# A change to a kernel

A Trainium2 kernel in raw Bass. Each change is traced through the code before it is run; then its result is given, and at the end why.

## The inputs

The reference program's inputs, by name, type and shape:

~~~text
x: float32 [64, 64, 256]
ctx_2048: float32 [64, 64, 256]
L0_attn_wq: float32 [256, 256]
L0_attn_wk: float32 [256, 256]
L0_attn_wv: float32 [256, 256]
L0_attn_wo: float32 [256, 256]
L0_attn_g: float32 [256]
L0_xattn_W_qkv: float32 [768, 256]
L0_xattn_W_o: float32 [256, 256]
L0_xattn_beta_q: float32 []
L0_xattn_beta_k: float32 []
L0_xattn_gate: float32 []
L0_xattn_log_tau: float32 []
L0_ffn_gate_w: float32 [16, 256]
L0_ffn_gate_b: float32 [16]
L0_ffn_w1_shared: float32 [256, 176]
L0_ffn_w2_shared: float32 [176, 256]
L0_ffn_w3_shared: float32 [256, 176]
L0_ffn_w1_routed: float32 [16, 256, 176]
L0_ffn_w2_routed: float32 [16, 176, 256]
L0_ffn_w3_routed: float32 [16, 256, 176]
~~~

## The kernel

This version passes the check below. Parts that the changes do not touch are left out, as marked.

~~~python
import numpy as np
import concourse.bass as bass
import concourse.mybir as mybir
from concourse.alu_op_type import AluOpType as ALU
from contextlib import ExitStack
F32 = mybir.dt.float32
R32 = mybir.dt.float32r
I32 = mybir.dt.int32
U32 = mybir.dt.uint32
BF16 = mybir.dt.bfloat16
ACT = mybir.ActivationFunctionType
AX = mybir.AxisListType
P = 128
B, L, D = 64, 64, 256
TOK = B * L
H, DH = 16, 16
STRIDE = WIN = 8
DC = D // P
GRP = TOK // (P * WIN)
SHARE = 0.55
LN_EPS, RMS_EPS = 1e-5, 1e-6
GT = 4
GTOK = GT * P
NG = TOK // GTOK
NCTX = 64
NE, TOPK, HID = 16, 4, 176
HC = HID // 2
CLIP = 54
DROP = NCTX - CLIP + 1
SLOTS = TOK + P
ROW, ID = 288, D + NE
N_PAD = NE * P
N_ROWS = NE * SLOTS + N_PAD
N_OUT = TOK + P + N_PAD
N_TILES = TOK * TOPK // P + NE - 1
STEPS_M = TOK // P
LAST = 3
NROW, NX1, NX3, NBACK = 3, 3, 5, 4
# ... lines 39 to 44 stand in the diff
            eng.sem_inc(flow.sem, flow.lead * flow.per)
class Flow:
    def __init__(self, sem, per=1, lead=1):
        self.sem, self.per, self.lead = sem, per, lead
    def sig(self, ins):
        ins.then_inc(self.sem, 1)
    def wait(self, eng, n, j=None):
        v = (n + self.lead) * self.per + (self.per if j is None else j)
        if not (isinstance(v, int) and v <= self.lead * self.per):
            eng.wait_ge(self.sem, v)
def attention_phase(nc, t, prefetch):
    ctx = ExitStack()
    with ctx:
        def sb(name, shape, dt=F32):
            return ctx.enter_context(nc.sbuf_tensor(name, shape, dt))
        def pb(name, shape):
            return ctx.enter_context(nc.psum_tensor(name, shape, F32))
        sems = []
        def sem(name):
            sems.append(nc.alloc_semaphore(name))
            return sems[-1]
        ctx.callback(nc.all_engine_barrier)
        ctx.callback(nc.clear_and_free_semaphores, sems)
        flows = []
        def flow(name, per=1, lead=1):
            flows.append(Flow(sem(name), per, lead))
            return flows[-1]
        XB = WIN
        w_raw = sb("w_raw", [P, 4, DC, D])
        w_neg = sb("w_neg", [P, DC, D])
        wq_f = sb("wq_f", [P, DC, D])
        wqk, wq_lo = sb("wqk", [P, DC, 2 * D], R32), sb("wq_lo", [P, DC, D], R32)
        wv_t, wo_t = sb("wv_t", [P, DC, D], R32), sb("wo_t", [P, DC, D])
        g_col = sb("g_col", [P, DC])
        ident = sb("ident", [P, P])
        ones = sb("ones", [P, P])
        bias_t = sb("bias_t", [P, WIN, H])
        wsum = sb("wsum", [P, 4])
        wscale = sb("wscale", [P, 4])
        whalf = sb("whalf", [P, 4])
        wnhalf = sb("wnhalf", [P, 4])
        qk_scale = sb("qk_scale", [P, 1])
        vo_scale = sb("vo_scale", [P, 1])
        power = sb("power", [P, 2])
        x_in = sb("x_in", [P, XB, D])
        stats = sb("stats", [P, 2, 6])
        mv = sb("mv", [P, WIN, 2])
        rs = sb("rs", [P, WIN, 4])
        rq = sb("rq", [P, WIN, 1])
        xh = sb("xh", [P, 2, D])
        u = sb("u", [P, WIN, D])
        qk = sb("qk", [P, 2, WIN, 2, D])
        v_sb = sb("v_sb", [P, 2, WIN, D])
        prod = sb("prod", [P, 2, WIN, D])
        sraw = sb("sraw", [P, 2, WIN, H])
        nm, rs1 = sb("nm", [P, WIN, 1]), sb("rs1", [P, WIN, 1])
        xt_hi, xt_lo = sb("xt_hi", [P, 2, DC, P], R32), sb("xt_lo", [P, 2, DC, P], R32)
        xt_f, ot = sb("xt_f", [P, 2, DC, P]), sb("ot", [P, 2, DC, P])
        sc = sb("sc", [P, WIN, H])
        mx = sb("mx", [P, H])
        pr = sb("pr", [P, 2, WIN, H])
        den = sb("den", [P, H])
        rden = sb("rden", [P, H])
        pv = sb("pv", [P, 2, WIN, D])
        ps_t = pb("ps_t", [P, 512])
        ps_qk = pb("ps_qk", [P, 512])
        ps_v = pb("ps_v", [P, 512])
        ps_o = pb("ps_o", [P, 512])
        ps_p = pb("ps_p", [P, 512])
        s_const = sem("s_const")
        s_settled = sem("s_settled")
        s_wraw = sem("s_wraw")
        s_init = sem("s_init")
        s_wsum = sem("s_wsum")
        s_wtot = sem("s_wtot")
        s_wq = sem("s_wq")
        s_pool0 = sem("s_pool0")
        s_x = [sem(f"s_x{k}") for k in range(XB)]
        f_st = [flow(f"f_st{k}", 16) for k in range(WIN)]
        f_stat, f_rstd, f_xh = flow("f_stat", 4), flow("f_rstd"), flow("f_xh")
        f_rq = flow("f_rq", 2)
        f_u, f_tr, f_hi, f_lo = flow("f_u"), flow("f_tr"), flow("f_hi", 2), flow("f_lo")
        f_pqk, f_qk, f_v, f_nm = flow("f_pqk"), flow("f_qk"), flow("f_v"), flow("f_nm", 2)
        f_prod_g = flow("f_prod_g")
        f_prod, f_sm, f_exp = flow("f_prod", 2), flow("f_sm", 3), flow("f_exp")
        f_pn, f_pv, f_o = flow("f_pn", 3), flow("f_pv"), flow("f_o")
        f_ot, f_p, f_x1 = flow("f_ot"), flow("f_p"), flow("f_x1")
# ... lines 132 to 463 left out
class CrossInputs:
    LOADS = 17
    ZEROS = 3
    def __init__(self, sb, sem, place):
# ... lines 468 to 474 left out
        self.ids, self.pad_row = sb("ids", [P, NG, GT], I32), sb("pad_row", [P, ROW])
# ... lines 476 to 482 left out
        pairs.append((self.gb[:, :], t["gb"].unsqueeze(0).to_broadcast([P, NE])))
        pairs += [(self.scal[:, k:k + 1], t[n].to_broadcast([P, 1])) for k, n in enumerate(("beta_q", "beta_k", "gate", "log_tau"))]
        pairs += [(self.tri[:, :], t["tri"]), (self.ident[:, :], t["ident"]), (self.base[:, :], t["bases"]),
                  (self.iota[:, :], t["number"][0:1, 0:NE].to_broadcast([P, NE])),
                  (self.ids[:, :, :], t["ids"]), (self.pad_row[:, :], t["pads"][0:P, :])]
        assert len(pairs) == self.LOADS
        for tile, source in pairs:
            eng.dma_start(tile, source).then_inc(self.s_w, 16)
        for n in range(2):
            eng.dma_start(self.ct[:, n, :, :], t["ctx_t"][n, :, :, :]).then_inc(self.s_ct[n], 16)
        eng.dma_start(t["xs"][NE * SLOTS:N_ROWS, :], t["pads"][P:P + N_PAD, :]).then_inc(self.s_pad, 16)
        eng.dma_start(t["out"][TOK:TOK + P, :], t["pads"][0:P, 0:D]).then_inc(self.s_pad, 16)
        eng.dma_start(t["out"][TOK + P:N_OUT, :], t["pads"][P:P + N_PAD, 0:D]).then_inc(self.s_pad, 16)
def cross_phase(nc, t, keep):
    ctx = ExitStack()
    with ctx:
        def sb(name, shape, dt=F32):
            return ctx.enter_context(nc.sbuf_tensor(name, shape, dt))
        sems = []
        def sem(name):
            sems.append(nc.alloc_semaphore(name))
            return sems[-1]
        ctx.callback(nc.all_engine_barrier)
        ctx.callback(nc.clear_and_free_semaphores, sems)
        flows = []
        def flow(name, per=1, lead=1):
            flows.append(Flow(sem(name), per, lead))
            return flows[-1]
        R = [ctx.enter_context(nc.psum_tensor(f"bank{k}", [P, 512], F32)) for k in range(8)]
        pre = keep["pre"]
        wq, wo, gw, w1s, w3s, w2s, gb, scal, tri, ident, ct = (
            pre.wq, pre.wo, pre.gw, pre.w1s, pre.w3s, pre.w2s, pre.gb, pre.scal, pre.tri, pre.ident, pre.ct)
        base, iota, s_w, s_pad, s_ct = pre.base, pre.iota, pre.s_w, pre.s_pad, pre.s_ct
        cf = sb("cf", [P, 8])
        gb_half = sb("gb_half", [P, NE])
        tri_b, ones_b = sb("tri_b", [P, P], BF16), sb("ones_b", [P, P], BF16)
        power = sb("powerb", [P, GT])
        place = keep["w13_hi"][:, :, :, :].bitcast(F32).rearrange("p c e h -> p (c e h)")
        late = keep["w2"][:, 0, :, :, :].bitcast(F32).rearrange("p c e d -> p (c e d)")
        G = GT * D
        x1 = place[:, 0:3 * G].rearrange("p (g t d) -> p g t d", g=NX1, t=GT)
        bp = place[:, 3 * G:5 * G].rearrange("p (g t d) -> p g t d", g=2, t=GT)
        xt2, at_ = (place[:, k * G:(k + 2) * G].rearrange("p (g c n) -> p g c n", g=2, c=DC) for k in (7, 9))
        xt3 = late[:, 0:NX3 * G].rearrange("p (g c n) -> p g c n", g=NX3, c=DC)
        x2 = late[:, NX3 * G:(NX3 + 2) * G].rearrange("p (g t d) -> p g t d", g=2, t=GT)
        xh2 = late[:, (NX3 + 2) * G:(NX3 + 3) * G].rearrange("p (t d) -> p t d", t=GT)
        rows = sb("rows", [P, NROW, GT, ROW])
        x2_back = sb("x2_back", [P, NBACK, 2, D])
        st = sb("st", [P, 2, GT, 6])
        mv = sb("mvb", [P, 2, GT, 2])
        ve = sb("ve", [P, 2, GT])
        rstd = sb("rstd", [P, 2, GT])
        nm = sb("nmb", [P, 2, GT])
        mx = sb("mxb", [P, GT])
        neg = sb("neg", [P, GT, NCTX])
        neg2 = sb("neg2", [P, GT, NCTX])
        m8 = sb("m8", [P, GT, 8])
        n8 = sb("n8", [P, GT, 8])
        ex = sb("ex", [P, GT, NCTX])
        pr = sb("prb", [P, GT, NCTX])
        prt = sb("prt", [P, GT, P])
        den = sb("denb", [P, GT])
        rden = sb("rdenb", [P, GT])
        th = sb("th", [P, GT, NE])
        sg = sb("sg", [P, GT, NE])
        t8 = sb("t8", [P, GT, 8])
        i8 = sb("i8", [P, GT, 8], U32)
        ek = sb("ek", [P, GT, TOPK])
        oh = sb("oh", [P, GT, TOPK, NE])
        sel_b = sb("sel_b", [P, GT, NE], BF16)
        gsum, grec = sb("gsum", [P, GT]), sb("grec", [P, GT])
        where_ = sb("where", [P, GT, NE])
        tm = sb("tm", [P, GT, TOPK, NE])
        slot_f = sb("slot_f", [P, GT * TOPK])
        slot = sb("slot", [P, 2, GT * TOPK], I32)
        g1 = sb("g1", [HC, 2, 2 * P])
        hs = sb("hs", [HC, 2, 2 * P])
        s_settled, s_coef, s_init = (sem(n) for n in ("sb_settled", "sb_coef", "sb_init"))
        s_cb, s_pads = sem("sb_cb"), sem("sb_pads")
        s_x1 = [sem(f"sb_x1{k}") for k in range(NX1)]
        f_sx2 = [flow(f"fb_sx2{k}", 16) for k in range(2)]
        f_back = [flow(f"fb_back{k}", 16) for k in range(NBACK)]
        f_done = [flow(f"fb_done{k}", 16) for k in range(NBACK)]
        f_sc = [flow(f"fb_sc{k}", 16 * GT * TOPK, 0) for k in range(NROW)]
        f = {n: flow("fb_" + n, per) for n, per in dict(
            stA=9, rsA=1, nmA=1, xhA=1, at_mm=2, at_ev=2, tA=1, tA_ev=2, bp_mm=1, bp_ev=2,
            sc_mm=1, neg=2, top=12, ex=1, pm=4, pt=1, pt_ev=2, y=1, x2=1,
            stC=9, rsC=1, nmC=1, xhC=1, tC=1, tC_ev=2, lg=1, th=1, rt=20, rk=1, rk_in=1, rd=1,
            shh=1, g1=1, hs=1, ys=1, xf=1).items()}
        def settle(eng):
            eng.sem_inc(s_settled, 1)
        tile_table = TileTable(sb, sem)
        def quad(k):
            return R[k][:, :].rearrange("p (t d) -> p t d", t=2)
        def norm(tag, src, xh, in_ready, out_free):
            i = 0 if tag == "A" else 1
            fst, frs, fnm, fxh = f["st" + tag], f["rs" + tag], f["nm" + tag], f["xh" + tag]
            def stats(eng, n):
                in_ready(eng, n)
                fnm.wait(eng, n - 1)
                for k in range(GT):
                    fst.sig(nc.vector.bn_stats(st[:, i, k, :], src(n)[:, k, :]))
                fst.wait(eng, n, GT)
                fxh.wait(eng, n - 1)
                settle(eng)
                for k in range(GT):
                    fst.sig(nc.vector.bn_aggr(mv[:, i, k, :], st[:, i, k, :]))
                fst.wait(eng, n, 2 * GT)
                frs.wait(eng, n - 1)
                fst.sig(nc.vector.tensor_scalar(ve[:, i, :], mv[:, i, :, 1], LN_EPS, None, ALU.add))
            def root(eng, n):
                fst.wait(eng, n)
                fxh.wait(eng, n - 1)
                fnm.wait(eng, n - 1)
                frs.sig(nc.gpsimd.tensor_tensor(rstd[:, i, :], ve[:, i, :], power[:, :], ALU.pow))
            def shift(eng, n):
                frs.wait(eng, n)
                fxh.wait(eng, n - 1)
                fnm.sig(nc.vector.scalar_tensor_tensor(nm[:, i, :], mv[:, i, :, 0], -1.0, rstd[:, i, :], ALU.mult, ALU.mult))
            def apply(eng, n):
                fnm.wait(eng, n)
                out_free(eng, n)
                for k in range(GT):
                    last = nc.scalar.activation(xh(n)[:, k, :], src(n)[:, k, :], ACT.Identity,
                                                bias=nm[:, i, k:k + 1], scale=rstd[:, i, k:k + 1])
                fxh.sig(last)
            return stats, root, shift, apply
        def transpose_tiles(banks, src):
            for ch in range(DC):
                for k in range(GT):
                    last = nc.tensor.transpose(R[banks[ch]][:, k * P:(k + 1) * P], src[:, k, ch * P:(ch + 1) * P], ident[:, :])
            return last
        def xh2_free(eng, n):
            f["tA"].wait(eng, n - 1)
        def row_free(eng, n):
            if n >= NROW:
                f_sc[n % NROW].wait(eng, n // NROW - 1)
        stA, rsA, nmA, xhA = norm("A", lambda n: x1[:, n % NX1, :, :], lambda n: xh2[:, :, :],
                                  lambda eng, n: eng.wait_ge(s_x1[n % NX1], 16 * (n // NX1 + 1)), xh2_free)
        stC, rsC, nmC, xhC = norm("C", lambda n: x2[:, n % 2, :, :], lambda n: rows[:, n % NROW, :, 0:D],
                                  lambda eng, n: f["x2"].wait(eng, n), row_free)
        def at_mm(oc):
            def go(eng, n):
                eng.wait_ge(s_ct[n % 2], 16 * (n // 2 + 1))
                f["bp_ev"].wait(eng, n - 1)
                for jc in range(DC):
                    last = nc.tensor.matmul(R[oc][:, :], wq[:, jc, oc * P:(oc + 1) * P], ct[:, n % 2, jc, :],
                                            start=jc == 0, stop=jc == DC - 1)
                f["at_mm"].sig(last)
            return go
        def at_ev(eng, n):
            f["sc_mm"].wait(eng, n - 2)
            eng.wait_ge(s_coef, COEF)
            for oc in range(DC):
                f["at_mm"].wait(eng, n, oc + 1)
                f["at_ev"].sig(nc.scalar.activation(at_[:, n % 2, oc, :], R[oc][:, :], ACT.Identity, scale=cf[:, 7:8]))
        def t_a(eng, n):
            f["xhA"].wait(eng, n)
            f["tA_ev"].wait(eng, n - 1)
            if before_ta[n] >= 0:
                f["xf"].wait(eng, before_ta[n])
            f["tA"].sig(transpose_tiles((2, 3), xh2))
        def t_a_ev(eng, n):
            f["tA"].wait(eng, n)
            f["sc_mm"].wait(eng, n - 2)
            for ch in range(DC):
                f["tA_ev"].sig(nc.scalar.activation(xt2[:, n % 2, ch, :], R[2 + ch][:, :], ACT.Copy))
        def bp_mm(eng, n):
            f["at_ev"].wait(eng, n)
            for q in range(GT):
                for ic in range(DC):
                    last = nc.tensor.matmul(R[q // 2][:, (q % 2) * D:(q % 2 + 1) * D], ct[:, n % 2, ic, q * P:(q + 1) * P],
                                            wo[:, ic, :], start=ic == 0, stop=ic == DC - 1)
            f["bp_mm"].sig(last)
        def bp_ev(eng, n):
            f["bp_mm"].wait(eng, n)
            f["y"].wait(eng, n - 2)
            for k in range(2):
                f["bp_ev"].sig(nc.scalar.activation(bp[:, n % 2, 2 * k:2 * k + 2, :], quad(k), ACT.Copy))
        def sc_mm(eng, n):
            f["at_ev"].wait(eng, n)
            f["tA_ev"].wait(eng, n)
            f["x2"].wait(eng, n - 1)
            for q in range(GT):
                for b in range(2):
                    o = R[4][b * L:(b + 1) * L, q * NCTX:(q + 1) * NCTX]
                    cols = slice(q * P + b * L, q * P + (b + 1) * L)
                    for ch in range(DC):
                        last = nc.tensor.matmul(o, xt2[:, n % 2, ch, cols], at_[:, n % 2, ch, cols], start=ch == 0, stop=ch == DC - 1)
            f["sc_mm"].sig(last)
        def negs(eng, n):
            s_ = R[4][:, 0:GT * NCTX].rearrange("p (t n) -> p t n", t=GT)
            f["sc_mm"].wait(eng, n)
            f["neg"].wait(eng, n - 1)
            f["neg"].sig(nc.vector.tensor_reduce(mx[:, :], s_, AX.X, ALU.max))
            f["neg"].wait(eng, n, 1)
            f["ex"].wait(eng, n - 1)
            f["top"].wait(eng, n - 1)
            f["pm"].wait(eng, n - 1)
            f["neg"].sig(nc.vector.tensor_tensor(neg[:, :, :], mx[:, :].unsqueeze(2).to_broadcast([P, GT, NCTX]), s_, ALU.subtract))
        def expo(eng, n):
            f["neg"].wait(eng, n)
            f["pm"].wait(eng, n - 1)
            f["ex"].sig(nc.scalar.activation(ex[:, :, :], neg[:, :, :], ACT.Exp, scale=-1.0))
        def tops(eng, n):
            f["neg"].wait(eng, n)
            f["pm"].wait(eng, n - 1)
            settle(eng)
            for k in range(GT):
                f["top"].sig(nc.vector.max(m8[:, k, :], neg[:, k, :]))
            f["top"].wait(eng, n, GT)
            settle(eng)
            for k in range(GT):
                f["top"].sig(nc.vector.match_replace(neg2[:, k, :], m8[:, k, :], neg[:, k, :], -1.0))
            f["top"].wait(eng, n, 2 * GT)
            settle(eng)
            for k in range(GT):
                f["top"].sig(nc.vector.max(n8[:, k, :], neg2[:, k, :]))
        def masks(eng, n):
            f["top"].wait(eng, n)
# ... lines 703 to 728 left out
                last = nc.tensor.matmul(R[4 + k // 2][:, (k % 2) * D:(k % 2 + 1) * D], prt[:, k, :], bp[:, n % 2, k, :],
                                        start=True, stop=True)
            f["y"].sig(last)
        def x2_(eng, n):
            f["pm"].wait(eng, n)
            f["x2"].wait(eng, n - 1)
            f["rd"].sig(nc.vector.reciprocal(rden[:, :], den[:, :]))
            f["y"].wait(eng, n)
            f["rd"].wait(eng, n)
            f["xhC"].wait(eng, n - 2)
            f_sx2[n % 2].wait(eng, n // 2 - 1)
            for k in range(GT):
                last = nc.vector.scalar_tensor_tensor(x2[:, n % 2, k, :], R[4 + k // 2][:, (k % 2) * D:(k % 2 + 1) * D],
                                                      rden[:, k:k + 1], x1[:, n % NX1, k, :], ALU.mult, ALU.add)
            f["x2"].sig(last)
        def t_c(eng, n):
            f["xhC"].wait(eng, n)
            f["rt"].wait(eng, n - 1)
            f["tC"].sig(transpose_tiles((6, 7), rows[:, n % NROW, :, 0:D]))
        def t_c_ev(eng, n):
            f["tC"].wait(eng, n)
            f["shh"].wait(eng, 2 * (n - NX3) + 1)
            for ch in range(DC):
                f["tC_ev"].sig(nc.scalar.activation(xt3[:, n % NX3, ch, :], R[6 + ch][:, :], ACT.Copy))
        LG, RK, TOT = 0, GT * NE, 2 * GT * NE
        def lg_mm(eng, n):
            f["tC_ev"].wait(eng, n)
            for k in range(GT):
                for ch in range(DC):
                    last = nc.tensor.matmul(R[6][:, LG + k * NE:LG + (k + 1) * NE], xt3[:, n % NX3, ch, k * P:(k + 1) * P],
                                            gw[:, ch, :], start=ch == 0, stop=ch == DC - 1)
            f["lg"].sig(last)
        def th_(eng, n):
            f["lg"].wait(eng, n)
            f["rt"].wait(eng, n - 1)
            f["th"].sig(nc.scalar.activation(th[:, :, :], R[6][:, LG:LG + GT * NE].rearrange("p (t e) -> p t e", t=GT),
                                             ACT.Tanh, scale=0.5))
        RT_A = 14
        def linker(eng, n, c):
            def link(ins, wait=True):
                f["rt"].sig(ins)
                c[0] += 1
                if wait:
                    f["rt"].wait(eng, n, c[0])
            return link
        def choose(eng, n):
            v = nc.vector
            c = [0]
            link = linker(eng, n, c)
            f["th"].wait(eng, n)
            f["rt"].wait(eng, n - 1)
            f["rk"].wait(eng, n - 1)
            link(v.scalar_tensor_tensor(sg[:, :, :], th[:, :, :], 0.5, gb_half[:, :].unsqueeze(1).to_broadcast([P, GT, NE]),
                                        ALU.mult, ALU.add))
            settle(eng)
            for k in range(GT):
                link(v.max(t8[:, k, :], sg[:, k, :]), wait=k == GT - 1)
            settle(eng)
            for k in range(GT):
                link(v.max_index(i8[:, k, :], t8[:, k, :], sg[:, k, :]), wait=k == GT - 1)
            link(v.tensor_copy(ek[:, :, :], i8[:, :, 0:TOPK]))
            link(v.tensor_tensor(oh[:, :, :, :].rearrange("p t k e -> p (t k) e"),
                                 iota[:, :].unsqueeze(1).to_broadcast([P, GT * TOPK, NE]),
                                 ek[:, :, :].rearrange("p t k -> p (t k)").unsqueeze(2).to_broadcast([P, GT * TOPK, NE]), ALU.is_equal))
            with nc.allow_low_precision(reason="a sum of at most one 1 and zeros is exact"):
                f["rk_in"].sig(v.tensor_reduce(sel_b[:, :, :], oh[:, :, :, :].rearrange("p t k e -> p t e k"), AX.X, ALU.add))
            link(v.tensor_reduce(gsum[:, :], t8[:, :, 0:TOPK], AX.X, ALU.add))
            link(v.reciprocal(grec[:, :], gsum[:, :]))
            link(v.tensor_tensor(rows[:, n % NROW, :, D:D + NE], sg[:, :, :], grec[:, :].unsqueeze(2).to_broadcast([P, GT, NE]), ALU.mult),
                 wait=False)
            assert c[0] == RT_A, c[0]
        def spread(eng, n):
            v = nc.vector
            c = [RT_A]
            link = linker(eng, n, c)
            link(v.tensor_copy(rows[:, n % NROW, :, ID:ID + 1].bitcast(I32), pre.ids[:, n, :].unsqueeze(2)), wait=False)
            f["rk"].wait(eng, n)
            link(v.tensor_tensor(where_[:, :, :], R[6][:, RK:RK + GT * NE].rearrange("p (t e) -> p t e", t=GT),
                                 base[:, :].unsqueeze(1).to_broadcast([P, GT, NE]), ALU.add))
            link(v.tensor_tensor(base[:, :], base[:, :], R[6][:, TOT:TOT + NE], ALU.add), wait=False)
            link(v.tensor_tensor(tm[:, :, :, :], oh[:, :, :, :], where_[:, :, :].unsqueeze(2).to_broadcast([P, GT, TOPK, NE]), ALU.mult))
            link(v.tensor_reduce(slot_f[:, :], tm[:, :, :, :].rearrange("p t k e -> p (t k) e"), AX.X, ALU.add))
            if n >= 2:
                f_sc[(n - 2) % NROW].wait(eng, (n - 2) // NROW)
            link(v.tensor_copy(slot[:, n % 2, :], slot_f[:, :]), wait=False)
            assert c[0] == f["rt"].per, c[0]
        def rk_mm(eng, n):
            f["rk_in"].wait(eng, n)
            for k in range(GT):
                o = R[6][:, RK + k * NE:RK + (k + 1) * NE]
                nc.tensor.matmul(o, tri_b[:, :], sel_b[:, k, :], start=True, stop=k == 0)
                for j in range(k):
                    nc.tensor.matmul(o, ones_b[:, :], sel_b[:, j, :], start=False, stop=j == k - 1)
            for k in range(GT):
                last = nc.tensor.matmul(R[6][:, TOT:TOT + NE], ones_b[:, :], sel_b[:, k, :], start=k == 0, stop=k == GT - 1)
            f["rk"].sig(last)
        def scatter(part):
            def go(eng, n):
                if part == 0:
# ... lines 828 to 833 stand in the diff
        def pair_banks(h):
            return (2, 3) if h < LATE_HALF or h % 2 == 0 else (0, 1)
        def sh_mm(eng, h):
            n, cols = h // 2, slice((h % 2) * 2 * P, (h % 2 + 1) * 2 * P)
            a, b = pair_banks(h)
            f["tC_ev"].wait(eng, n)
            if h < LATE_HALF:
                f["xf"].wait(eng, h - 1)
            else:
                f["xf"].wait(eng, h - 2)
                f["bp_ev"].wait(eng, NG - 1)
            f["tA_ev"].wait(eng, sh_after_ta[h])
            for bank, w in ((a, w1s), (b, w3s)):
                for hc in range(2):
                    for ch in range(DC):
                        last = nc.tensor.matmul(R[bank][0:HC, hc * 2 * P:(hc + 1) * 2 * P], w[:, ch, hc * HC:(hc + 1) * HC],
                                                xt3[:, n % NX3, ch, cols], start=ch == 0, stop=ch == DC - 1)
            f["shh"].sig(last)
        def g1_(eng, h):
            f["shh"].wait(eng, h)
            f["hs"].wait(eng, h - 1)
            f["g1"].sig(nc.scalar.activation(g1[:, :, :], R[pair_banks(h)[0]][0:HC, :].rearrange("p (c n) -> p c n", c=2), ACT.Silu))
        def hs_(eng, h):
            f["g1"].wait(eng, h)
            f["ys"].wait(eng, h - 1)
            f["hs"].sig(nc.vector.tensor_tensor(hs[:, :, :], R[pair_banks(h)[1]][0:HC, :].rearrange("p (c n) -> p c n", c=2),
                                                g1[:, :, :], ALU.mult))
        def ys_mm(eng, h):
            f["hs"].wait(eng, h)
            for k in range(2):
                for hc in range(2):
                    last = nc.tensor.matmul(R[pair_banks(h)[0]][:, k * D:(k + 1) * D], hs[:, hc, k * P:(k + 1) * P],
                                            w2s[:, hc, :], start=hc == 0, stop=hc == 1)
            f["ys"].sig(last)
        def xf_(eng, h):
            f["ys"].wait(eng, h)
            f_back[h % NBACK].wait(eng, h // NBACK)
            f["xf"].sig(nc.vector.tensor_tensor(x2_back[:, h % NBACK, :, :], quad(pair_banks(h)[0]), x2_back[:, h % NBACK, :, :], ALU.add))
        def half_rows(h):
            return t["out"][h * 2 * P:(h + 1) * 2 * P, :].rearrange("(t p) d -> p t d", p=P)
        def load_x1(eng, n):
            f["x2"].wait(eng, n - NX1)
            f["xhA"].wait(eng, n - NX1)
            eng.dma_start(x1[:, n % NX1, :, :], t["x1g"][n, :, :, :].rearrange("t p d -> p t d")).then_inc(s_x1[n % NX1], 16)
        def load_ct(eng, n):
            f["bp_mm"].wait(eng, n - 2)
            f["at_mm"].wait(eng, n - 2)
            eng.dma_start(ct[:, n % 2, :, :], t["ctx_t"][n, :, :, :]).then_inc(s_ct[n % 2], 16)
        def store_x2(eng, n):
            f["x2"].wait(eng, n)
            eng.dma_start(t["outg"][n, :, :, :].rearrange("t p d -> p t d"), x2[:, n % 2, :, :]).then_inc(f_sx2[n % 2].sem, 16)
        def load_back(eng, h):
            f_sx2[(h // 2) % 2].wait(eng, h // 4)
            f_done[h % NBACK].wait(eng, h // NBACK - 1)
            eng.dma_start(x2_back[:, h % NBACK, :, :], half_rows(h)).then_inc(f_back[h % NBACK].sem, 16)
        def store_done(eng, h):
            f["xf"].wait(eng, h)
            eng.dma_start(half_rows(h), x2_back[:, h % NBACK, :, :]).then_inc(f_done[h % NBACK].sem, 16)
        def store_pads(eng):
            eng.wait_ge(s_w, 16 * pre.LOADS)
            eng.wait_ge(keep["s_pad_at"], 1)
            for e in range(NE):
                at = eng.value_load(keep["pad_at"][0:1, e:e + 1], min_val=e * SLOTS, max_val=(e + 1) * SLOTS - P)
                eng.dma_start(t["xs"][bass.ds(at, P), :], pre.pad_row[:, :]).then_inc(s_pads, 16)
        def load_weights(eng, k):
            if k < 4:
                r, ch = ("w1r", "w3r")[k // 2], k % 2
                eng.dma_start(keep["w13"][:, ch, :, (k // 2) * HID:(k // 2 + 1) * HID],
                              t[r].rearrange("e (c p) h -> c p e h", p=P)[ch, :, :, :]).then_inc(keep["s_w"], 16)
            else:
                eng.dma_start(keep["w2"][0:HC, 1, k - 4, :, :].bitcast(F32),
                              t["w2r"].rearrange("e (c p) d -> c p e d", p=HC)[k - 4, :, :, :]).then_inc(keep["s_w"], 16)
        def table(eng, n):
            if n == NG - 1:
                f["rt"].wait(eng, n)
                tile_table.on_vector(nc, eng, base, ident, R[7], keep["table"], keep["before"], keep["pad_at"], keep["s_pad_at"])
        def table_mm(eng, n):
            if n == NG - 1:
                tile_table.on_tensor(nc, eng, tri, R[7])
        plan = [
            (1, "t", 1, sc_mm), (1.2, "t", 2, t_c), (1.3, "t", 0, at_mm(0)), (1.4, "t", 2, lg_mm), (2, "t", 0, at_mm(1)),
            (3, "t", 1, p_t), (5, "t", 1, y_mm), (6, "t", 0, bp_mm), (6.5, "t", 2, rk_mm), (8.5, "t", 2, table_mm), (9, "t", 0, t_a),
            (0.5, "v", 0, stA), (1, "v", 1, negs), (1.1, "v", 1, tops), (1.3, "v", 1, masks), (1.4, "v", 0, nmA),
            (2, "v", 2, choose), (5.5, "v", 1, x2_), (5.6, "v", 1, stC), (5.8, "v", 2, spread), (5.9, "v", 2, table), (7, "v", 1, nmC),
            (1, "s", 2, t_c_ev), (1.1, "s", 1, expo), (1.3, "s", 2, th_), (2, "s", 0, at_ev), (3, "s", 1, p_t_ev),
            (5, "s", 0, xhA), (6, "s", 0, bp_ev), (7, "s", 1, xhC), (9, "s", 0, t_a_ev),
            (1, "g", 3, scatter(2)), (2, "g", 0, rsA), (3, "g", 3, scatter(3)), (4, "g", 1, rsC), (5, "g", 2, scatter(0)),
            (6, "g", 2, scatter(1)),
        ]
        half_plan = [(4, "t", sh_mm), (4, "s", g1_), (4, "v", hs_), (8, "t", ys_mm), (8, "v", xf_)]
        ITER = NG + LAST
        def halves(i):
            return HALVES.get(i, ())
        before_ta = [max([h for i in range(n + 1) for h in halves(i)], default=-1) for n in range(NG)]
        sh_after_ta = {h: min(i - 1, NG - 1) for i in range(ITER) for h in halves(i)}
        def run(eng, who):
            for i in range(ITER):
                mine = [(o, what, i - stage) for o, w, stage, what in plan if w == who and 0 <= i - stage < NG]
                mine += [(o if k == 0 else 10 + k + o / 10, what, h) for k, h in enumerate(halves(i)) for o, w, what in half_plan if w == who]
                for _, what, n in sorted(mine, key=lambda m: m[0]):
                    what(eng, n)
        block = ctx.enter_context(nc.Block())
        @block.sync
        def _(eng):
            open_flows(eng, flows)
            load_x1(eng, 0)
            load_x1(eng, 1)
            tile_table.load(eng, t)
            for i in range(ITER):
                if 2 <= i + 1 < NG:
                    load_x1(eng, i + 1)
                    load_ct(eng, i + 1)
                if 1 <= i < 7:
                    load_weights(eng, i - 1)
                if 0 <= i - 1 < NG:
                    store_x2(eng, i - 1)
                if i == NG + 1:
                    store_pads(eng)
                for h in halves(i):
                    store_done(eng, h)
                for h in halves(i + 1):
                    load_back(eng, h)
            for k in range(2):
                f_sx2[k].wait(eng, NG // 2 - 1)
            for k in range(NBACK):
                f_done[k].wait(eng, 2 * NG // NBACK - 1)
            for n in range(NG - NROW, NG):
                f_sc[n % NROW].wait(eng, n // NROW)
            eng.wait_ge(s_pads, 16 * NE)
        @block.gpsimd
        def _(eng):
            nc.gpsimd.memset(power[:, :], -0.5).then_inc(s_init, 1)
            nc.gpsimd.memset(rows[:, :, :, ID:ROW], 0.0).then_inc(s_init, 1)
            nc.gpsimd.memset(prt[:, :, :], 0.0).then_inc(s_init, 1)
            eng.wait_ge(s_init, 3)
            eng.wait_ge(s_pad, 16 * pre.ZEROS)
            run(eng, "g")
        @block.scalar
        def _(eng):
            eng.wait_ge(s_w, 16 * pre.LOADS)
            nc.scalar.activation(cf[:, 0:1], scal[:, 2:3], ACT.Exp, scale=-1.0).then_inc(s_coef, 1)
            nc.scalar.activation(cf[:, 1:2], scal[:, 3:4], ACT.Exp).then_inc(s_coef, 1)
            eng.wait_ge(s_init, 3)
            run(eng, "s")
        @block.vector
        def _(eng):
            v = nc.vector
            eng.wait_ge(s_w, 16 * pre.LOADS)
            eng.wait_ge(s_coef, 2)
            k = [2]
            def link(ins):
                k[0] += 1
                ins.then_inc(s_coef, 1)
                eng.wait_ge(s_coef, k[0])
            link(v.tensor_scalar(cf[:, 2:3], cf[:, 0:1], 1.0, None, ALU.add))
            link(v.reciprocal(cf[:, 3:4], cf[:, 2:3]))
            link(v.tensor_tensor(cf[:, 4:5], cf[:, 3:4], scal[:, 0:1], ALU.mult))
            link(v.tensor_scalar(cf[:, 5:6], cf[:, 3:4], -1.0, 1.0, ALU.mult, ALU.add))
            link(v.tensor_tensor(cf[:, 5:6], cf[:, 5:6], scal[:, 1:2], ALU.mult))
            link(v.tensor_tensor(cf[:, 6:7], cf[:, 4:5], cf[:, 5:6], ALU.add))
            link(v.tensor_scalar(cf[:, 7:8], cf[:, 6:7], D ** -0.5, cf[:, 1:2], ALU.mult, ALU.mult))
            assert k[0] == COEF
            link(v.tensor_scalar(gb_half[:, :], gb[:, :], 0.5, None, ALU.add))
            v.tensor_copy(tri_b[:, :], tri[:, :]).then_inc(s_cb, 1)
            v.memset(ones_b[:, :], 1.0).then_inc(s_cb, 1)
            eng.wait_ge(s_init, 3)
            run(eng, "v")
        @block.tensor
        def _(eng):
            eng.wait_ge(s_w, 16 * pre.LOADS)
            eng.wait_ge(s_cb, 2)
            run(eng, "t")
def expert_phase(nc, t, keep):
    ctx = ExitStack()
    with ctx:
        def sb(name, shape, dt=F32):
            return ctx.enter_context(nc.sbuf_tensor(name, shape, dt))
        def sem(name):
            return ctx.enter_context(nc.semaphore(name))
        U, YB, AHEAD, BULK = 16, 8, 13, 8
        table, w13, w2 = keep["table"], keep["w13"], keep["w2"]
        R = [ctx.enter_context(nc.psum_tensor(f"cbank{k}", [P, 512], F32)) for k in range(8)]
        ident = sb("identc", [P, P])
        before = keep["before"]
        xg = sb("xg", [P, U, ROW])
        w13_hi, w13_lo = keep["w13_hi"], w13.bitcast(R32)
        xt_hi, xt_lo = sb("xtc_hi", [P, 2, DC, P], R32), sb("xtc_lo", [P, 2, DC, P], R32)
        h2 = sb("h2", [P, 2, HID])
        hh = sb("hh", [P, 2, HID])
        sg = sb("sgc", [P, 2, HID])
        st_hi, st_lo = sb("stc_hi", [HC, 2, 2, P], R32), sb("stc_lo", [HC, 2, 2, P], R32)
        w2_hi, w2_lo = w2[0:HC, 0, :, :, :], w2[0:HC, 1, :, :, :]
        yw = sb("yw", [P, YB, D])
        s_settled, s_c, s_done = sem("sc_settled"), sem("sc_c"), sem("sc_done")
        s_e = [sem(f"sc_e{k}") for k in range(U)]
        f_o = [Flow(sem(f"sc_o{k}"), 16, 0) for k in range(U)]
        f = {n: Flow(sem("fc_" + n)) for n in ("t", "t_hi", "t_ev", "h", "h2", "hh", "sg", "st", "st_hi", "st_ev", "y", "y_ev")}
        s_hi, s_lo = sem("sc_hi"), sem("sc_lo")
        def settle(eng):
            eng.sem_inc(s_settled, 1)
        def split_hi(eng, n, p):
            if n < NE:
                nc.scalar.activation(w13_hi[:, :, n, :], w13[:, :, n, :], ACT.Copy).then_inc(s_hi, 1)
                nc.scalar.activation(w2_hi[:, :, n, :], w2_lo[:, :, n, :].bitcast(F32), ACT.Copy).then_inc(s_hi, 1)
        def split_lo(eng, n, p):
            if n < NE:
                eng.wait_ge(s_hi, 2 * n + 1)
                nc.vector.tensor_tensor(w13_lo[:, :, n, :], w13[:, :, n, :], w13_hi[:, :, n, :].bitcast(F32),
                                        ALU.subtract).then_inc(s_lo, 1)
                eng.wait_ge(s_hi, 2 * n + 2)
                nc.vector.tensor_tensor(w2_lo[:, :, n, :], w2_lo[:, :, n, :].bitcast(F32), w2_hi[:, :, n, :].bitcast(F32),
# ... lines 1045 to 1187 left out
        def sem(name):
            return ctx.enter_context(nc.semaphore(name))
# ... lines 1190 to 1197 left out
                    before=sb("before", [1, N_TILES], I32), pad_at=sb("pad_at", [1, NE], I32),
# ... lines 1199 to 1203 left out
def arrange(i):
# ... lines 1205 to 1213 left out
    return dict(
# ... lines 1215 to 1219 left out
        ctx_t=np.ascontiguousarray(i["ctx_2048"].reshape(NG, GTOK, DC, P).transpose(0, 3, 2, 1)),
# ... lines 1221 to 1223 left out
        ids=np.ascontiguousarray((token.T[:, None, :] + GTOK * np.arange(NG)[None, :, None]).astype(np.int32)), pads=pads,
        bases=np.ascontiguousarray(np.broadcast_to((SLOTS * np.arange(NE)).astype(f32), (P, NE))),
        number=np.ascontiguousarray(np.broadcast_to(np.arange(N_TILES, dtype=f32), (NE, N_TILES))), **one)
def kernel(**inputs):
# ... lines 1228 to 1237 left out
    rows = r.results[0]["out_dram"][:TOK].reshape(B, STRIDE, WIN, D)
    return np.ascontiguousarray(rows.transpose(0, 2, 1, 3)).reshape(B, L, D)
~~~

## The check

Each version is built for the chip and then run in the instruction-level simulator with its race detector on. The run must end, and the outputs must be finite and agree with the reference within bounds. A version can fail by a data race, a semaphore race, a deadlock, NaN or inf, wrong values, a read of memory that it has not written, or a refusal by the build. The simulator fills memory that was never written with NaN and refuses most reads of bytes that still belong to an earlier tile.

## Change 1, to the kernel above

~~~diff
--- before.py
+++ after.py
@@ -39,6 +39,7 @@
 HALVES = {3: (0,), 4: (1,), 5: (2,), 6: (3,), 7: (4,), 8: (5, 6, 7), 9: (8, 9, 10, 11), 10: (12, 13, 14, 15)}
 LATE_HALF = 5
 COEF = 9
+IN_FLIGHT = 2
 def open_flows(eng, flows):
     for flow in flows:
         if flow.lead:
@@ -828,6 +829,8 @@
                     f["rt"].wait(eng, n)
                     settle(eng)
                 for k in range(part * TOPK, (part + 1) * TOPK):
+                    if k >= IN_FLIGHT:
+                        f_sc[n % NROW].wait(eng, n // NROW, 16 * (k - IN_FLIGHT + 1))
                     nc.gpsimd.indirect_dma_start(t["xs"], bass.IndirectOffsetOnAxis(ap=slot[:, n % 2, k:k + 1].bitcast(U32), axis=0),
                                                  rows[:, n % NROW, k // TOPK, :], None).then_inc(f_sc[n % NROW].sem, 16)
             return go
~~~

### Trace

1. Hunk 1 adds the constant `IN_FLIGHT = 2`. Hunk 2 adds, inside `scatter(part)`, a wait on the gpsimd queue before each indirect DMA with `k >= 2`. It uses the semaphore `f_sc[n % NROW]`, the same one those DMAs increment. No buffer, bank, shape or address changes.

2. Value of the wait. `f_sc` is built as `flow(f"fb_sc{k}", 16 * GT * TOPK, 0)`, so `per` is 256 and `lead` is 0. `Flow.wait(eng, n // NROW, 16 * (k - 1))` gives v = 256 * (n // 3) + 16 * (k - 1). For n = 0: k = 2 waits for 16, k = 3 for 32, k = 15 for 224. For n = 7, on slot 1: k = 2 waits for 512 + 16 = 528, and k = 15 for 736. `v <= self.lead * self.per` compares with 0, so none is skipped.

3. Can the wait hang? Before DMA k on tile n, DMAs 0 to k-1 of the tile have been issued, worth 16k. The threshold is 16(k-1), 16 below that. For n >= 3 the previous user of the slot contributes 256 per trip in full. For part 2, k = 8 waits for 112 while parts 0 and 1 have issued eight DMAs, worth 128. The target is always issued ahead on the same queue. The DMAs need no later gpsimd instruction to complete, so this does not close a cycle.

4. Does the queue order disturb other tiles? At iteration i the plan runs scatter(2) and scatter(3) for n = i-3, then scatter(0) and scatter(1) for n = i-2. The two tiles lie on different `f_sc` entries, since n and n+1 differ mod 3. `rsA` and `rsC` on gpsimd become later, but they depend on vector work, and the new waits depend only on DMAs. No loop forms.

5. Is the carry-over from tile n-3 complete when tile n starts incrementing? `row_free` makes `xhC(n)` wait for `f_sc[n % NROW]` at 256 * (n // 3) in full. `choose`, `spread` and then `f["rt"].wait(eng, n)` in part 0 follow through the tC and th chain. So the base of 256 * (n // 3) is settled, and only increments of tile n itself are in question.

6. Which increments can meet the new wait? At k = 2, n = 0, DMA 0 and DMA 1 have both been issued with `.then_inc(f_sc[n % NROW].sem, 16)`, and nothing stands between them, because the wait is skipped for k = 0 and 1. The wait is for 16. DMA 0 finishing gives 16. DMA 1 finishing first also gives 16. Partial counts from both can add to 16 as well. Does issuing both from gpsimd order them? The Trainium skill's DMA page says DMAs through one engine are not ordered in completion, that nothing orders them across the 16 engines, and that two DMAs in flight sharing one semaphore let an early wait be filled by the later one. It advises one semaphore per in-flight slot. So different increments can meet this wait.

7. A middle trip, k = 8: the wait for 112 comes after eight DMAs worth 128. Does the earlier chain pin six of them down? The k = 7 wait for 96 was met with seven issued, and any six could have met it. Now any seven of eight suffice. The ambiguity persists through k = 15, where 224 is met by any 14 of 15.

8. How do the other waits on this semaphore compare? `spread` waits with `f_sc[(n - 2) % NROW].wait(eng, (n - 2) // NROW)`, which is the full 256 for that trip, and `row_free` and the final sync loop do likewise. All sixteen DMAs must land for those. The x1, ct and back loads have a semaphore per slot. The new line alone takes an intermediate count with two transfers outstanding on it.

9. Is data harmed? The 16 scatters read `rows` and `slot`, both still guarded by full counts, and the new wait frees no buffer. Values, memory bounds and build legality are unaffected: a `wait_ge` with an integer on gpsimd is already used in this block.

10. Weighing. Deadlock closes by step 3 and data order by step 9. What remains is step 6: the first tile's k = 2 wait can be satisfied by either of two unordered increments, which is a semaphore race by structure, whatever the actual timing. The forecast is that the race detector objects there. The uncertainty left is whether it credits same-queue DMAs with ordered completions.

Verdict before the run: it fails with a semaphore race (chance of passing: 20 in 100).

### Result

The version failed with a semaphore race.

~~~text
SemaphoreRace: Pool (I-3500) waits for semaphore $124 fb_sc0 >= 16, which can be met by Pool (I-3494) (incremented it to 16) and also by Pool (I-3497) (incremented it to 32): on hardware the wait may pass after either.
~~~

## Trying a fix

Step 6 found it: on `fb_sc0`, the k = 2 wait (I-3500) for 16 meets two outstanding scatters, I-3494 (reaching 16) and I-3497 (reaching 32). A repair must wait only for everything issued; pausing at each full pair does that without further semaphores, including step 7's waits.

~~~diff
--- before.py
+++ after.py
@@ -830,6 +830,6 @@
                     settle(eng)
                 for k in range(part * TOPK, (part + 1) * TOPK):
-                    if k >= IN_FLIGHT:
-                        f_sc[n % NROW].wait(eng, n // NROW, 16 * (k - IN_FLIGHT + 1))
+                    if k >= IN_FLIGHT and k % IN_FLIGHT == 0:
+                        f_sc[n % NROW].wait(eng, n // NROW, 16 * k)
                     nc.gpsimd.indirect_dma_start(t["xs"], bass.IndirectOffsetOnAxis(ap=slot[:, n % 2, k:k + 1].bitcast(U32), axis=0),
                                                  rows[:, n % NROW, k // TOPK, :], None).then_inc(f_sc[n % NROW].sem, 16)
~~~

The waits at k = 2, 4, up to 14 ask for 32, 64, up to 224 above the tile's base, exactly what was issued, and every later increment follows the wait on the same queue. At most two scatters of a tile stay outstanding. No deadlock arises, since issued DMAs finish unaided, and the full waits of 256 are unchanged. The small remaining risk is a second fault hidden behind the first. Chance of passing: 93 in 100.

The patched version passed the check.

The pass confirms that waiting for all scatters issued so far removes the race, and the build and values hold; the patched version was not run on a chip. It adds more order than a window of two needs: each even k from 2 waits for both earlier scatters, so the overlap across pairs is given up. Waiting for everything issued is not the only repair, as the try had it: one semaphore for each outstanding scatter would make the wait for the older one unambiguous and keep the window of two. As in the change, k = 0 and k = 1 wait for nothing, so two tiles together can have four in flight.

## Why change 1 failed

The Trainium skill's DMA page says that nothing orders DMAs across the engines, and that a later DMA can fill an early wait on a shared semaphore. At k = 2 the wait counts one increment, and the increment of the second scatter is ordered neither after the wait nor after the increment of the first.

On a chip the early pass would only loosen the throttle: `rows` and `slot` are reused after full 256 counts, so no data is harmed by the printed code (not run).

Before the change every wait on these semaphores was for a whole multiple of 256.

The trace in hindsight. The verdict was right, by the right cause. Steps 6 and 7 decided it, and both hold. The closing doubt, whether the checker credits scatters on one queue with ordered completion, is settled for this wait on the semaphore that they share: it does not. Steps 3 and 9, no deadlock and no data harm, agree with the code; the failing run stopped at the race and does not test them. The patched version ran to the end with higher thresholds at even k, equal to all that the tile had issued, which fits step 3's point that issued scatters complete unaided. No step rested on left-out lines.

To carry over. When a wait for a partial count is added on a semaphore that several DMAs increment, look at each increment that the wait does not count. Unless it is ordered after the wait, or after the increments that the wait counts, the wait is ambiguous, even when all the DMAs come from one issuing queue.
